# Block sums of the second layer on split float32r operands, with a fourth lane and a reordered tail

A Trainium2 kernel in raw Bass, reviewed for correctness before it was run.

## The reference

~~~python
import numpy as np
import jax
import jax.numpy as jnp
def _softmax(x, axis=-1):
    return jax.nn.softmax(x, axis=axis)
def _gelu(x):
    return jax.nn.gelu(x, approximate=True)
def _silu(x):
    return jax.nn.silu(x)
def _sigmoid(x):
    return jax.nn.sigmoid(x)
def _layernorm(x, axis=-1, eps=1e-05):
    m = jnp.mean(x, axis=axis, keepdims=True)
    v = jnp.var(x, axis=axis, keepdims=True)
    return (x - m) / jnp.sqrt(v + eps)
def _scatter_add(tgt, idx, src, axis=0):
    return tgt.at[idx].add(src)
def _segment_sum(src, seg, n):
    return jax.ops.segment_sum(src, seg, n)
kernel_name = 'mk_cond_resid_d2_seqx_r4_969e3c'
def setup_inputs(seed: int=0):
    np.random.seed(seed)
    _w = jnp.asarray
    def _rec_inputs():
        import jax
        import jax.numpy as jnp
        _rk = jax.random.key(seed)
        x = -0.0005207 + 1.001 * jax.random.normal(jax.random.fold_in(_rk, 1), (2, 1024, 256), jnp.float32)
        _lenS = 1024 - jax.random.randint(jax.random.fold_in(_rk, 7), (2,), 0, max(1, 1024 // 4) + 1, jnp.int32)
        _lenS2 = 1024 - jax.random.randint(jax.random.fold_in(_rk, 8), (2,), 0, max(1, 1024 // 4) + 1, jnp.int32)
        fside_Bx8_0 = jax.random.uniform(jax.random.fold_in(_rk, 11), (2, 8), jnp.float32, 0.0, 0.556406)
        condB_sharedgateprob = jax.random.uniform(jax.random.fold_in(_rk, 12), (2,), jnp.float32, 0.0, 0.794948)
        itok_B_0_2 = jax.random.randint(jax.random.fold_in(_rk, 13), (2,), 0, 3, jnp.int32)
        return (x, fside_Bx8_0, condB_sharedgateprob, itok_B_0_2)
    x, fside_Bx8_0, condB_sharedgateprob, itok_B_0_2 = _rec_inputs()
    def _L0_cond_setup():
        import jax, jax.numpy as jnp
        import numpy as np
        E, B, S, D, F = (8, 2, 256, 256, 1024)
        key = jax.random.key(seed)
        ks = jax.random.split(key, 9)
        sc_d = 1.0 / np.sqrt(D)
        sc_f = 1.0 / np.sqrt(F)
        hidden_states = jax.random.normal(ks[0], (B, S, D), dtype=jnp.float32)
        gating_probs = jax.nn.softmax(jax.random.normal(ks[1], (B, E), dtype=jnp.float32), axis=-1)
        shared_gate_prob = jax.nn.sigmoid(jax.random.normal(ks[2], (B, 1), dtype=jnp.float32))
        Wg = jax.random.normal(ks[3], (E, D, F), dtype=jnp.float32) * sc_d
        Wu = jax.random.normal(ks[4], (E, D, F), dtype=jnp.float32) * sc_d
        Wd = jax.random.normal(ks[5], (E, F, D), dtype=jnp.float32) * sc_f
        Sg = jax.random.normal(ks[6], (D, F), dtype=jnp.float32) * sc_d
        Su = jax.random.normal(ks[7], (D, F), dtype=jnp.float32) * sc_d
        Sd = jax.random.normal(ks[8], (F, D), dtype=jnp.float32) * sc_f
        return {'hidden_states': hidden_states, 'gating_probs': gating_probs, 'shared_gate_prob': shared_gate_prob, 'Wg': Wg, 'Wu': Wu, 'Wd': Wd, 'Sg': Sg, 'Su': Su, 'Sd': Sd}
    _L0_cond_all = _L0_cond_setup()
    _L0_cond_in = {k: v for k, v in _L0_cond_all.items() if k in ('Wg', 'Wu', 'Wd', 'Sg', 'Su', 'Sd')}
    del _L0_cond_all
    def _L1_cond_setup():
        import jax, jax.numpy as jnp
        import numpy as np
        NEG_INF = -1e+30
        key = jax.random.key(seed)
        k1, k2, k3, k4, k5 = jax.random.split(key, 5)
        B, S, D, A = (16, 256, 256, 64)
        hidden = jax.random.normal(k1, (B, S, D), dtype=jnp.float32)
        W1 = jax.random.normal(k2, (D, A), dtype=jnp.float32) / np.sqrt(D)
        b1 = jax.random.normal(k3, (A,), dtype=jnp.float32) * 0.01
        v = jax.random.normal(k4, (A,), dtype=jnp.float32) / np.sqrt(A)
        prompt_type_ids = jax.random.randint(k5, (B,), 0, 3, dtype=jnp.int32)
        return {'hidden': hidden, 'W1': W1, 'b1': b1, 'v': v, 'prompt_type_ids': prompt_type_ids}
    _L1_cond_all = _L1_cond_setup()
    _L1_cond_in = {k: v for k, v in _L1_cond_all.items() if k in ('W1', 'b1', 'v')}
    del _L1_cond_all
    return {'x': x, 'fside_Bx8_0': fside_Bx8_0, 'condB_sharedgateprob': condB_sharedgateprob, 'itok_B_0_2': itok_B_0_2, 'L0_cond_Wg': _L0_cond_in['Wg'], 'L0_cond_Wu': _L0_cond_in['Wu'], 'L0_cond_Wd': _L0_cond_in['Wd'], 'L0_cond_Sg': _L0_cond_in['Sg'], 'L0_cond_Su': _L0_cond_in['Su'], 'L0_cond_Sd': _L0_cond_in['Sd'], 'L1_cond_W1': _L1_cond_in['W1'], 'L1_cond_b1': _L1_cond_in['b1'], 'L1_cond_v': _L1_cond_in['v']}
def reference(x, fside_Bx8_0, condB_sharedgateprob, itok_B_0_2, L0_cond_Wg, L0_cond_Wu, L0_cond_Wd, L0_cond_Sg, L0_cond_Su, L0_cond_Sd, L1_cond_W1, L1_cond_b1, L1_cond_v):
    import jax
    import jax.numpy as jnp
    def _L0_cond_ref(hidden_states, gating_probs, shared_gate_prob, Wg, Wu, Wd, Sg, Su, Sd):
        import jax, jax.numpy as jnp
        import numpy as np
        E, B, S, D, F = (8, 2, 256, 256, 1024)
        h = hidden_states
        g = jnp.einsum('bsd,edf->ebsf', h, Wg)
        u = jnp.einsum('bsd,edf->ebsf', h, Wu)
        expert_outs = jnp.einsum('ebsf,efd->ebsd', jax.nn.silu(g) * u, Wd)
        expert_output = jnp.einsum('be,ebsd->bsd', gating_probs, expert_outs)
        shared = jnp.einsum('bsf,fd->bsd', jax.nn.silu(h @ Sg) * (h @ Su), Sd)
        sg = shared_gate_prob[:, :, None]
        return (1.0 - sg) * expert_output + sg * shared
    def _L1_cond_ref(hidden, W1, b1, v, prompt_type_ids):
        import jax, jax.numpy as jnp
        import numpy as np
        NEG_INF = -1e+30
        B, S, D = hidden.shape
        attn_in = jnp.tanh(jnp.einsum('bsd,da->bsa', hidden, W1) + b1)
        scores = jnp.einsum('bsa,a->bs', attn_in, v)
        idx = jnp.arange(S)
        j = idx[:, None]
        l = idx[None, :]
        prefix_m = l <= j
        postfix_m = l >= j
        cloze_m = l != j
        pt = prompt_type_ids[:, None, None]
        mask = jnp.where(pt == 0, prefix_m[None], jnp.where(pt == 1, postfix_m[None], cloze_m[None]))
        masked_scores = jnp.where(mask, scores[:, None, :], NEG_INF)
        p = jax.nn.softmax(masked_scores, axis=-1)
        cnt = jnp.sum(mask, axis=-1).astype(hidden.dtype)
        pooled = jnp.einsum('bjl,bld->bjd', p, hidden) / cnt[..., None]
        return pooled
    x = x + _L0_cond_ref(x, fside_Bx8_0, condB_sharedgateprob[:, None], L0_cond_Wg, L0_cond_Wu, L0_cond_Wd, L0_cond_Sg, L0_cond_Su, L0_cond_Sd)
    x = x + _L1_cond_ref(x, L1_cond_W1, L1_cond_b1, L1_cond_v, itok_B_0_2)
    return x
_drawn_inputs = setup_inputs
def setup_inputs(seed=0):
    import zlib
    import numpy as np
    out = dict(_drawn_inputs(seed))
    spreads = {}
    factors = {'L1_cond_W1': 19.605, 'L1_cond_b1': 64.0, 'L1_cond_v': 38.561}
    for name, (base, spread) in spreads.items():
        noise = np.random.default_rng([zlib.crc32(name.encode()), seed]).standard_normal(out[name].shape)
        drawn = base * np.exp(spread * noise) if base else spread * noise
        out[name] = jnp.asarray(drawn.astype(out[name].dtype))
    for name, factor in factors.items():
        out[name] = (out[name] * factor).astype(out[name].dtype)
    return out
~~~

## The kernel before

This version passed the check below.

Parts that the change does not touch are left out, as marked.

~~~python
from contextlib import ExitStack
from math import prod
import concourse.bass as bass
from concourse import mybir
F32 = mybir.dt.float32
F32R = mybir.dt.float32r
I32 = mybir.dt.int32
ALU = mybir.AluOpType
ACT = mybir.ActivationFunctionType
AX_X = mybir.AxisListType.X
P = 128
BANK = 512
NEG_INF = -1e30
XQ = {1: 0, 2: 1, 7: 2, 6: 3, 4: 4, 5: 5, 3: 6}
WQ = {1: 0, 2: 1, 3: 2, 5: 3, 7: 4, 6: 5, 4: 6}
NP = 7
def cond_resid_kernel(nc, x, fside, shared_gate, prompt_type, Wg, Wu, Wd, Sg, Su, Sd, W1, b1, v, out):
    B, S, D = x.shape
    E, _, F = Wg.shape
    A = W1.shape[1]
    KD = D // P
    NT = S // BANK
    NJ = S // P
    NEXP = E + 1
    FT = F // P
    CHUNK = 4
    FIRST = 8
    LAST = 12
    PAIR = 2
    LAG = 2
    HB = LAG + 1
    RING = 6
    RAWS = 2
    JB = BANK // D
    NB = NJ // JB
    PIECE = 2
    XA = D + 2
    LANES = (0, 32, 64)
    LANE = 32
    tiles = [(e, f) for e in range(NEXP) for f in range(FT)]
    uses, groups, turn_of = [], [], {}
    def turn(b, numbers):
        for k, n in enumerate(numbers):
            turn_of.setdefault(n, k)
            groups.append((b, n, k == 0, k == len(numbers) - 1))
    while tiles:
        size = FIRST if not uses else LAST if len(tiles) == LAST else CHUNK
# ... lines 48 to 52 left out
    NU, NG = len(uses), len(groups)
# ... lines 54 to 68 left out
    with ExitStack() as ctx:
        base = (nc.sbuf_base + 511) // 512 * 512
        cursor = [base]
        def place(name, shape, dt, offset):
            return nc.alloc_sbuf_tensor_at(name, shape, dt, offset=offset)
        def sb(name, shape, dt=F32):
# ... lines 75 to 77 left out
        def bank(name):
            return ctx.enter_context(nc.psum_tensor(name, [P, BANK], F32))
        def banks(name, n):
            return ctx.enter_context(nc.psum_tensor(name, [P, n, BANK], F32))
        def sem(name):
            return ctx.enter_context(nc.semaphore(name))
        xT = sb("xT", [P, B, KD, S])
        l1_at = []
        xs_hi, xs_lo = [], []
        for b in range(B):
            l1_at.append(cursor[0])
            xs_hi.append(sb(f"xs_hi{b}", [P, NP, BANK], F32R))
            xs_lo.append(sb(f"xs_lo{b}", [P, NP, BANK], F32R))
            cursor[0] = l1_at[b] + 5 * S * 4 + (NJ * XA * 4 + 511) // 512 * 512 + S * 4
        s_tmp = [place(f"s_tmp{n}", [P, BANK], F32, l1_at[n // 2] + (2 * NP + n % 2) * BANK * 4) for n in range(4)]
        raw = sb("raw", [P, RAWS, 8, PAIR * P])
        raw_d = sb("raw_d", [P, RAWS, PAIR, D])
        wd_hi = sb("wd_hi", [P, RING, D], F32R)
        wd_lo = sb("wd_lo", [P, RING, D], F32R)
        wq_hi = sb("wq_hi", [P, RING // 2, NP, P], F32R)
        wq_lo = sb("wq_lo", [P, RING // 2, NP, P], F32R)
        x_at = cursor[0]
        wq_hi2 = sb("wq_hi2", [P, RING // 2, NP, P], F32R)
        wq_lo2 = sb("wq_lo2", [P, RING // 2, NP, P], F32R)
        x_nat = place("x_nat", [P, B, NJ, D], F32, x_at)
        silu0 = sb("silu0", [P, 2, BANK])
        silu1 = sb("silu1", [P, BANK])
        p7_sb = sb("p7_sb", [P, BANK])
        v_part = sb("v_part", [P, BANK])
# ... lines 107 to 153 left out
        cnt = sb("cnt", [P, B, NJ])
        score_col = sb("score_col", [P, B, P])
        blk_max = sb("blk_max", [P, B])
        blk_max_diag = sb("blk_max_diag", [NJ, B, NJ])
        blk_arg = sb("blk_arg", [P, B, NJ])
        carry_max = sb("carry_max", [P, B])
        carry_bias = sb("carry_bias", [P, B, NJ])
        blk_mask_to = sb("blk_mask_to", [P, B, NJ])
        e_blk = sb("e_blk", [P, B, NJ])
        blk_sum = sb("blk_sum", [P, B, XA], F32R)
        den = sb("den", [P, B, NJ])
        rden = sb("rden", [P, B, NJ])
        assert cursor[0] <= nc.sbuf_usable_end
        attnT, carry, carry_r, x1, probT, neg_max, e_diag = [], [], [], [], [], [], []
        row, row_self, row_before, row_after, neg, neg_r = [], [], [], [], [], []
        for b in range(B):
            at = l1_at[b]
            probT.append(place(f"probT{b}", [P, NJ, P], F32, at))
            at += S * 4
            neg_max.append(place(f"neg_max{b}", [2 * LANE, NJ, P], F32R, at))
            carry_r.append(place(f"carry_r{b}", [P, S], F32R, at))
            at += S * 4
            e_diag.append(place(f"e_diag{b}", [P, NJ, P], F32, at))
            at += S * 4
            attnT.append(place(f"attnT{b}", [P, BANK], F32, at))
            at += BANK * 4
            carry.append(place(f"carry{b}", [P, S], F32, at))
            at += S * 4
            for name, where in (("row", row), ("row_self", row_self), ("row_before", row_before),
                                ("row_after", row_after), ("neg", neg)):
                where.append(place(f"{name}{b}", [P, P], F32, at))
                at += P * 4
            neg_r.append(place(f"neg_r{b}", [2 * LANE, P], F32R, at))
            at += P * 4
            x1.append(place(f"x1_{b}", [P, NJ, XA], F32, at))
            assert at + NJ * XA * 4 <= l1_at[b] + 5 * S * 4 + (NJ * XA * 4 + 511) // 512 * 512 + S * 4
        acc_of = [banks(f"acc_of{t}", KD) for t in range(NT)]
        acc = [[acc_of[t][:, d, :] for t in range(NT)] for d in range(KD)]
        g_ps = bank("g_ps")
        e_ps = bank("e_ps")
        v_both = banks("v_both", 2)
        v_ps = [v_both[:, i, :] for i in range(2)]
        x_loaded = [[sem(f"x_loaded{b}{i}") for i in range(NJ // PIECE)] for b in range(B)]
        gates_loaded = sem("gates_loaded")
        l1_loaded = sem("l1_loaded")
        ones_ready = sem("ones_ready")
# ... lines 200 to 234 left out
        h_hi_done = [sem(f"h_hi_done{t}") for t in range(NT)]
        h_split = [sem(f"h_split{t}") for t in range(NT)]
        down_done = [sem(f"down_done{t}") for t in range(NT)]
        acc_read = [sem(f"acc_read{t}") for t in range(NT)]
        attn_done = sem("attn_done")
        tanh_done = sem("tanh_done")
        x1_done = sem("x1_done")
        x1_copied = sem("x1_copied")
        x1_ones = sem("x1_ones")
        col_done = sem("col_done")
        col_ready = sem("col_ready")
        row_done = sem("row_done")
        row_copied = sem("row_copied")
        row_edges = sem("row_edges")
        blk_done = sem("blk_done")
        max_done = sem("max_done")
        max_copied = sem("max_copied")
        dve_l1 = sem("dve_l1")
        e_done = sem("e_done")
# ... lines 254 to 263 left out
        stored = sem("stored")
        DVE_L1 = {}
        def dve_steps(b, *names):
            for name in names:
                DVE_L1[name, b] = len(DVE_L1) + 1
        HEAD = 2
        BLOCKS = ("blkmax", "diag", "before", "after")
        JOINS = ("bias", "max1", "max2")
        CARRIED = ("carg", "earg", "cmax")
        EDIAG = tuple(f"ediag{at}" for at in LANES)
        MAXIMA = ("neg", "negr", "negl", "neg0", "neg1")
        dve_steps(0, *BLOCKS, *CARRIED, *JOINS, *MAXIMA[:4], "parg0", "neg1", "parg1", *EDIAG)
        dve_steps(1, *BLOCKS, *JOINS, *CARRIED, *MAXIMA, "parg0", "parg1", *EDIAG)
        dve_steps(0, *(f"{n}{j}" for j in range(0, NJ, HEAD) for n in ("den", "rden")))
        dve_steps(1, *(f"{n}{j}" for j in range(0, NJ, HEAD) for n in ("den", "rden")))
        L1_AT = end_of_b[0] + LAG + 1
        X1 = [[e_ps, g_ps, g_ps, e_ps], [g_ps, v_ps[1], g_ps, e_ps]]
        COL = e_ps[:, 0:NJ]
        ROW = [ps[:, 0:P] for ps in (g_ps, acc[0][NT - 1])]
        BLK = [ps[:, 0:NJ] for ps in (e_ps, acc[1][NT - 1])]
        MAXB = [[e_ps, e_ps], [acc[d][NT - 1] for d in range(KD)]]
        SUM = [ps[:, 0:XA] for ps in (v_ps[0], g_ps)]
        POOLED_PAIR = [acc_of[0], v_both]
        POOLED = [acc[0][0], acc[1][0], *v_ps]
        def weights(n):
            hi, lo = (wq_hi, wq_lo) if n % RING < RING // 2 else (wq_hi2, wq_lo2)
            return hi[:, n % RING % (RING // 2)], lo[:, n % RING % (RING // 2)]
        CONST_STEPS = 2 * NT + 2 + 4 + 2 + 1 + 3 + 1 + 1 + 1 + 1 + 6 + 3 + 3 + B * (2 + 4 + 6 + 3)
        SQ = {5: 0, 7: 1, 6: 2, 3: 3}
        BLOCK = {1: (0, 0), 2: (0, 1), 4: (1, 1)}
        ROUNDED = ((1, 2, 4, 7, 6, 5, 3), (1, 2, 7, 6, 4, 5, 3))
        COPIED = (1, 4, 2)
        def sum_of(b, q):
            if b == 0:
                return {7: acc[0][1], 5: v_ps[1], 6: acc[0][0], 3: acc[1][0]}[q][:]
            return s_tmp[SQ[q]][:]
        def x_source(b, q):
# ... lines 301 to 317 left out
        def load_d(queue, m):
            e, f = uses[m * PAIR]
            d = Wd[e] if e < E else Sd
            queue.dma_start(raw_d[:, m % RAWS, :, :],
                            d[f * P:(f + PAIR) * P, :].rearrange("(j p) d -> p j d", p=P)).then_inc(staged_d[m % RAWS], 16)
        def load_x(queue, b, i):
            queue.dma_start(x_nat[:, b, i * PIECE:(i + 1) * PIECE, :], x_dram[b, i]).then_inc(x_loaded[b][i], 16)
        @block.sync
        def _(sp):
# ... lines 327 to 333 left out
            load_gu(sp, 1)
            sp.dma_start(probs[:], fside.unsqueeze(0).broadcast_to([P, B, E])).then_inc(gates_loaded, 16)
            sp.dma_start(sg[:], shared_gate.unsqueeze(0).broadcast_to([P, B])).then_inc(gates_loaded, 16)
            load_d(sp, 0)
            for i in range(NJ // PIECE):
                load_x(sp, 1, i)
            load_d(sp, 1)
            sp.dma_start(ptype_i[:], prompt_type.unsqueeze(0).broadcast_to([P, B])).then_inc(l1_loaded, 16)
            sp.dma_start(W1_sb[:, :, A:2 * A], W1.rearrange("(k p) a -> p k a", p=P)).then_inc(l1_loaded, 16)
            for t in range(NT):
# ... lines 344 to 356 left out
        def _(pool):
# ... lines 358 to 461 left out
            def make_gates():
                pool.wait_ge(gates_loaded, 2 * 16)
                nc.gpsimd.tensor_scalar(sg_rest[:], sg[:], -1.0, 1.0, ALU.mult, ALU.add).then_inc(gate_step, 1)
                nc.gpsimd.tensor_copy(gates[:, :, E:NEXP], sg[:].unsqueeze(2)).then_inc(gate_step, 1)
                pool.wait_ge(gate_step, 2)
                nc.gpsimd.tensor_tensor(gates[:, :, 0:E], probs[:], sg_rest[:].unsqueeze(2).broadcast_to([P, B, E]),
                                        ALU.mult).then_inc(gate_step, 1)
            EXTRA = {13: constants, 17: flags, 21: lambda: masks(0), 25: lambda: masks(1)}
            combine_pair(0)
            for n in range(NU):
# ... lines 472 to 478 left out
                if n == 0:
                    hi, lo = weights(PAIR)
                    pool.wait_ge(gu_hi_done, PAIR + 1)
                    pool.wait_ge(gu_split, PAIR)
                    nc.gpsimd.tensor_tensor(lo[:], raw[:, 1, 1:8, 0:P], hi[:].bitcast(F32), ALU.subtract).then_inc(gu_split, 1)
            assert steps[0] == CONST_STEPS
            def rest_carry(b, n):
                half, rows = slice(n * BANK, (n + 1) * BANK), slice(LANES[2], LANES[2] + LANE)
                pool.wait_ge(carry_rounded, b * NT + n + 1)
                nc.gpsimd.tensor_tensor(carry_r[b][rows, half], carry[b][rows, half],
                                        carry_r[b][rows, half].bitcast(F32), ALU.subtract).then_inc(carry_done, 1)
            for b in range(B):
                pool.wait_ge(p_done[3], end_of_b[b] + 1)
                nc.gpsimd.memset(x1[b][:, :, D:XA], 1.0).then_inc(x1_ones, 1)
                nc.gpsimd.memset(e_diag[b][:], 0.0).then_inc(diag_zeroed, 1)
            pool.wait_ge(d_split, NU)
            pool.wait_ge(x1_ones, B)
            pool.wait_ge(diag_zeroed, B)
            for b in range(B):
                for n in range(NT):
                    if b * NT + n:
                        pool.wait_ge(carry_done, b * NT + n)
                    rest_carry(b, n)
        @block.scalar
        def _(act):
            load_x(act, 0, 1)
            load_w(act, 0, Wg, (0,), slice(1, 3), first_g)
            load_w(act, 0, Wu, (0,), slice(0, 4, 3), first_u)
            act.wait_ge(ones_ready, 2)
            nc.scalar.activation(warm[:], zero[:], ACT.Silu).then_inc(warm_done, 1)
            def copy_xT(b, *blocks):
                for t, k in blocks:
                    act.wait_ge(xT_done, (b * NT + t) * KD + k + 1)
                    nc.scalar.activation(xT[:, b, k, t * BANK:(t + 1) * BANK], acc[k][t][:],
                                         ACT.Copy).then_inc(xT_copied, 1)
            def round_x(b, q):
                if q in SQ:
                    act.wait_ge(s_done[b], SQ[q] + 1)
                elif b == 0:
                    act.wait_ge(xT_done, BLOCK[q][0] * KD + BLOCK[q][1] + 1)
                nc.scalar.activation(xs_hi[b][:, XQ[q], :], x_source(b, q), ACT.Copy).then_inc(xs_hi_done[b], 1)
            def round_w(n):
                act.wait_ge(t_step, 3 * (n // PAIR + 2 if n >= PAIR else n + 1))
                if n >= RING:
                    act.wait_ge(p_done[3], final_group[n - RING] + 1)
                elif n >= RING // 2:
                    act.wait_ge(xT_done, B * KD * NT)
                s, j = n // PAIR % RAWS, n % PAIR
                part = slice(2 if n == 1 else 0, NP)
                nc.scalar.activation(weights(n)[0][:, part, :], raw[:, s, 1 + part.start:8, j * P:(j + 1) * P],
                                     ACT.Copy).then_inc(gu_hi_done, 1)
            def seed(i):
                act.wait_ge(p_done[1], i + 1)
                if i >= 2:
                    act.wait_ge(h_split[0], i - 1)
                elif i == 1:
                    act.wait_ge(xs_split[0], XQ[5] + 1)
                nc.scalar.activation(v_ps[i % 2][:], g_ps[:], ACT.Copy).then_inc(seeded, 1)
            def gate_first(i):
                act.wait_ge(p_done[2], i + 1)
                if i >= 2:
                    act.wait_ge(h_done[0], i - 1)
                nc.scalar.activation(silu0[:, i % 2, :], g_ps[:], ACT.Silu).then_inc(silu0_done, 1)
            def keep_p7(i):
                act.wait_ge(p_done[7], i + 1)
                if i:
                    act.wait_ge(up1_done, i)
                nc.scalar.activation(p7_sb[:], e_ps[:], ACT.Copy).then_inc(p7_copied, 1)
            def keep_v(i):
                act.wait_ge(p_done[6], i + 1)
                if i:
                    act.wait_ge(gate1_done, i)
                nc.scalar.activation(v_part[:], v_ps[i % 2][:], ACT.Copy).then_inc(v_copied, 1)
            def gate_second(i):
                act.wait_ge(gate1_done, i + 1)
# ... lines 554 to 556 left out
            def round_h(t, i):
                act.wait_ge(h_done[t], i + 1)
                if i >= HB:
                    act.wait_ge(down_done[t], i - HB + 1)
                nc.scalar.activation(h_hi[t][:, i % HB, :], h_of(t, i), ACT.Copy).then_inc(h_hi_done[t], 1)
            def tanh(b):
                act.wait_ge(attn_done, b + 1)
                nc.scalar.activation(attnT[b][:], e_ps[:], ACT.Tanh, bias=b1_sb[:, 0:1]).then_inc(tanh_done, 1)
            def copy_col(b):
                act.wait_ge(col_done, b + 1)
                n = len(LANES)
                nc.scalar.activation(score_col[:, b, 0:n * LANE].rearrange("p (n j) -> p n j", j=LANE)[:, :, 0:NJ],
                                     COL.unsqueeze(1).broadcast_to([P, n, NJ]), ACT.Copy).then_inc(col_ready, 1)
            def copy_row(b):
                act.wait_ge(row_done, b + 1)
                nc.scalar.activation(row[b][:], ROW[b], ACT.Copy).then_inc(row_copied, 1)
                nc.scalar.activation(row_self[b][:], ROW[b], ACT.Identity,
                                     bias=f_self[:, b:b + 1]).then_inc(row_copied, 1)
            def copy_max(n):
                act.wait_ge(max_done, n + 1)
                nc.scalar.activation(carry[0][:, n * BANK:(n + 1) * BANK], MAXB[0][n][:],
                                     ACT.Copy).then_inc(max_copied, 1)
            def copy_x1(b, *banks):
                for n in banks:
                    act.wait_ge(x1_done, b * NB + n + 1)
                    nc.scalar.activation(x1[b][:, n * JB:(n + 1) * JB, 0:D],
                                         X1[b][n][:].rearrange("p (j d) -> p j d", d=D),
                                         ACT.Copy).then_inc(x1_copied, 1)
            def exp_blocks(b):
                act.wait_ge(dve_l1, DVE_L1["earg", b])
                nc.scalar.activation(e_blk[:, b, :], e_blk[:, b, :], ACT.Exp).then_inc(e_done, 1)
            def copy_sum(b):
                act.wait_ge(sum_done, b + 1)
                nc.scalar.activation(blk_sum[:, b, :], SUM[b], ACT.Copy).then_inc(sum_rounded, 1)
            def exp_carry(b, blocks):
                act.wait_ge(dve_l1, DVE_L1["bias", b])
                for j in blocks:
                    n, at = j * P // BANK, slice(j * P % BANK, j * P % BANK + P)
                    src = carry[b][:, j * P:(j + 1) * P]
                    if b == 0:
                        act.wait_ge(max_copied, n + 1)
                    else:
                        act.wait_ge(dve_l1, DVE_L1[f"parg{n}", b])
                        src = MAXB[b][n][:, at]
                    nc.scalar.activation(carry[b][:, j * P:(j + 1) * P], src, ACT.Exp,
                                         bias=carry_bias[:, b, j:j + 1]).then_inc(carry_exp, 1)
            def round_carry(b, n):
                half = slice(n * BANK, (n + 1) * BANK)
                act.wait_ge(carry_exp, b * NJ + (n + 1) * BANK // P)
                act.wait_ge(max_done, (b + 1) * NT)
                nc.scalar.activation(carry_r[b][:, half], carry[b][:, half], ACT.Copy).then_inc(carry_rounded, 1)
            def exp_probs(b, blocks):
                act.wait_ge(col_ready, b + 1)
                for j in blocks:
                    act.wait_ge(dve_l1, DVE_L1[f"parg{j * P // BANK}", b])
                    nc.scalar.activation(probT[b][:, j, :], probT[b][:, j, :], ACT.Exp,
                                         bias=score_col[:, b, j:j + 1]).then_inc(prob_done, 1)
# ... lines 614 to 639 left out
            act.wait_ge(staged_g[0], 16)
            nc.scalar.activation(weights(1)[0][:, 0:2, :], raw[:, 0, 1:3, P:PAIR * P], ACT.Copy).then_inc(gu1_hi_done, 1)
            gate_first(0)
            round_x(0, 6)
# ... lines 644 to 681 left out
            exp_carry(0, range(NJ))
            for n in range(NT):
                round_carry(0, n)
            exp_probs(0, range(NJ))
            tanh(1)
            copy_x1(1, 0)
            copy_col(1)
            copy_row(1)
            copy_x1(1, 1)
            exp_blocks(1)
            copy_sum(0)
            copy_x1(1, 2, 3)
            halves = [range(n * BANK // P, (n + 1) * BANK // P) for n in range(NT)]
            for blocks in halves:
                exp_probs(1, blocks)
            exp_carry(1, halves[0])
            round_carry(1, 0)
            exp_carry(1, halves[1])
            round_carry(1, 1)
            copy_sum(1)
        @block.vector
        def _(dve):
            nc.vector.memset(blank[:].bitcast(F32), 0.0).then_inc(blank_ready, 1)
            def half_of(b, t, k):
                return xT[:, b, k, t * BANK:(t + 1) * BANK]
            def combine_x(b, q):
                a11, a12, a21, a22 = (half_of(b, t, k) for t in range(NT) for k in range(KD))
                if b:
                    dve.wait_ge(xs_split[0], NP)
                dst = sum_of(b, q)
                if q == 5:
# ... lines 713 to 724 left out
            def rest_x(b, q):
# ... lines 726 to 728 left out
                nc.vector.tensor_tensor(xs_lo[b][:, XQ[q], :], x_source(b, q),
                                        xs_hi[b][:, XQ[q], :].bitcast(F32), ALU.subtract).then_inc(xs_split[b], 1)
            def rest_w(n):
                dve.wait_ge(gu_hi_done, n + 1)
                if n == PAIR + 1:
                    dve.wait_ge(gu_split, n)
                hi, lo = weights(n)
                s, j = n // PAIR % RAWS, n % PAIR
                part = slice(2 if n == 1 else 0, NP)
                nc.vector.tensor_tensor(lo[:, part, :], raw[:, s, 1 + part.start:8, j * P:(j + 1) * P],
                                        hi[:, part, :].bitcast(F32), ALU.subtract).then_inc(gu_split, 1)
            rest_x(0, 1)
            rest_x(0, 2)
# ... lines 742 to 853 left out
                k, rows = BANK // P, 2 * LANE
                step_done(f"neg{n}", b, nc.vector.tensor_tensor(
                    neg_max[b][:, n * k:(n + 1) * k, :],
                    neg_r[b][:].bitcast(F32).unsqueeze(1).broadcast_to([rows, k, P]),
                    blk_same[0:rows, n * k:(n + 1) * k].unsqueeze(2).broadcast_to([rows, k, P]), ALU.mult))
            def prob_args(b, n):
                dve.wait_ge(max_done, b * NT + n + 1)
                if b == 0:
                    dve.wait_ge(max_copied, n + 1)
                k = BANK // P
                step_done(f"parg{n}", b, nc.vector.tensor_tensor(
                    probT[b][:, n * k:(n + 1) * k, :], MAXB[b][n][:].rearrange("p (j q) -> p j q", q=P),
                    mask[:, b, :].unsqueeze(1).broadcast_to([P, k, P]), ALU.add))
            def block_weights(b):
                dve.wait_ge(e_done, b + 1)
                dve.wait_ge(diag_zeroed, b + 1)
                for at in LANES:
                    step_done(f"ediag{at}", b, nc.vector.tensor_tensor(
                        e_diag[b][:, :, at:at + NJ], e_blk[:, b, :].unsqueeze(2).broadcast_to([P, NJ, NJ]), eye[:],
                        ALU.mult))
            def rest_sum(b):
                rows = slice(LANES[1], LANES[1] + LANE)
                dve.wait_ge(sum_rounded, b + 1)
                nc.vector.tensor_tensor(blk_sum[rows, b, :], SUM[b][rows, :], blk_sum[rows, b, :].bitcast(F32),
                                        ALU.subtract).then_inc(sum_copied, 1)
            def finish(b, blocks):
                for j in blocks[::HEAD]:
                    n, two = b * NJ + j, slice(j, j + HEAD)
                    pair = POOLED_PAIR[n // HEAD % len(POOLED_PAIR)]
                    dve.wait_ge(pool_done, n + HEAD)
                    step_done(f"den{j}", b, nc.vector.tensor_tensor(den[:, b, two], pair[:, :, D], cnt[:, b, two],
                                                                    ALU.mult))
# ... lines 886 to 888 left out
                    for i in range(HEAD):
                        nc.vector.scalar_tensor_tensor(out=x_nat[:, b, j + i, :], in0=pair[:, i, 0:D],
                                                       scalar=rden[:, b, j + i:j + i + 1], in1=x1[b][:, j + i, 0:D],
                                                       op0=ALU.mult, op1=ALU.add).then_inc(out_done, 1)
            def second_layer(k):
                if k == 1:
                    dve.wait_ge(const_step, CONST_STEPS)
                    block_maxima(0)
                elif k == 2:
# ... lines 898 to 929 left out
                rest_h(1, i)
                rest_h(0, i)
                second_layer(i - L1_AT)
                if i == 2:
                    dve.wait_ge(xT_copied, len(BLOCK) + KD * NT)
                for q in COMBINE_X1.get(i, ()):
                    combine_x(1, q)
                for q in REST_X1.get(i, ()):
                    rest_x(1, q)
            block_weights(0)
            add_acc(0, NG - 1)
            add_acc(1, NG - 1)
            block_maxima(1)
            maxima_beside(1)
            max_joins(1)
            carried_maxima(1)
            negative_maxima(1)
            for n in range(NT):
                spread_out(1, n)
            rest_sum(0)
            for n in range(NT):
                prob_args(1, n)
            block_weights(1)
            finish(0, range(6))
            rest_sum(1)
            finish(0, range(6, NJ))
            finish(1, range(NJ))
        @block.tensor
        def _(pe):
            def transpose_x(b, *halves):
                n = NJ // NT
                for t in halves:
                    for k in range(KD):
                        for j in range(n):
                            if k == 0 and j % PIECE == 0:
                                pe.wait_ge(x_loaded[b][(t * n + j) // PIECE], 16)
                            mm = nc.tensor.transpose(acc[k][t][:, j * P:(j + 1) * P],
                                                     x_nat[:, b, t * n + j, k * P:(k + 1) * P], ident[:])
                        mm.then_inc(xT_done, 1)
            def keep_busy(n, *banks):
                for k in range(n):
# ... lines 971 to 975 left out
            def product(q, i, ps, start):
# ... lines 977 to 980 left out
                three_pass(ps[:], hi[:, WQ[q], :], lo[:, WQ[q], :], xs_hi[b][:, XQ[q], :], xs_lo[b][:, XQ[q], :],
                           start, True).then_inc(p_done[q], 1)
            def gate_start(i):
                n = groups[i][1]
# ... lines 985 to 988 left out
                elif i == first_group[n]:
                    pe.wait_ge(gu_split, n + 1)
                if i:
                    pe.wait_ge(silu0_done, i)
# ... lines 993 to 998 left out
            def p7(i):
                if i < 2:
                    pe.wait_ge(gu_split, i + 1)
                if i:
                    pe.wait_ge(gate1_done, i)
# ... lines 1004 to 1017 left out
            def down(t, i):
# ... lines 1019 to 1026 left out
                for d in range(KD):
                    cols = slice(d * P, (d + 1) * P)
                    mm = three_pass(acc[d][t][:], wd_hi[:, n % RING, cols], wd_lo[:, n % RING, cols],
                                    h_hi[t][:, i % HB, :], h_lo[t][:, i % HB, :], first, end)
                mm.then_inc(down_done[t], 1)
            def attn(b):
                for t in range(NT):
                    pe.wait_ge(acc_read[t], KD * acc_of_b[b])
                    for k in range(KD):
                        mm = nc.tensor.matmul(e_ps[:], W1_sb[:, k, (1 - t) * A:(1 - t) * A + P],
                                              xT[:, b, k, t * BANK:(t + 1) * BANK], start=t == 0 and k == 0,
                                              stop=t == NT - 1 and k == KD - 1, skip_group_check=True)
                mm.then_inc(attn_done, 1)
            def score_cols(b):
                pe.wait_ge(tanh_done, b + 1)
                n = NJ // NT
                for j in range(n):
                    mm = nc.tensor.matmul(COL[:, j::n], attnT[b][:, j * P:(j + 1) * P], v_sb[:], start=True, stop=True)
                mm.then_inc(col_done, 1)
            def score_rows(b):
                pe.wait_ge(col_ready, b + 1)
                nc.tensor.transpose(ROW[b], score_col[:, b, :], ident[:]).then_inc(row_done, 1)
            def spread_blocks(b):
                pe.wait_ge(dve_l1, DVE_L1["diag", b])
                nc.tensor.matmul(BLK[b], ones[0:NJ, :], blk_max_diag[:, b, :], start=True,
                                 stop=True).then_inc(blk_done, 1)
            def spread_maxima(b, n):
                pe.wait_ge(dve_l1, DVE_L1[f"neg{n}", b])
                nc.tensor.matmul(MAXB[b][n][:], ones[0:2 * LANE, :].bitcast(F32R),
                                 neg_max[b][:, n * BANK // P:(n + 1) * BANK // P, :],
                                 start=True, stop=True).then_inc(max_done, 1)
            def transpose_x1(b, *banks):
                for n in banks:
                    if b == 0 and n >= 2:
                        pe.wait_ge(x1_copied, n - 1)
                    elif n == 2:
                        pe.wait_ge(x1_copied, NB + 1)
                    elif n == 3:
                        pe.wait_ge(col_ready, B)
                    for j in range(JB):
                        for k in range(KD):
                            tok = (n * JB + j) * P
                            mm = nc.tensor.transpose(X1[b][n][:, j * D + k * P:j * D + (k + 1) * P],
                                                     xT[:, b, k, tok:tok + P], ident[:])
                    mm.then_inc(x1_done, 1)
            def block_sums(b, blocks):
                pe.wait_ge(dve_l1, DVE_L1[EDIAG[-1], b])
                pe.wait_ge(x1_copied, NB * (b + 1))
                pe.wait_ge(x1_ones, b + 1)
                for j in blocks:
                    mm = nc.tensor.matmul(SUM[b], e_diag[b][:, j, :], x1[b][:, j, 0:XA],
                                          start=j == 0, stop=j == NJ - 1, skip_group_check=True)
                if NJ - 1 in blocks:
                    mm.then_inc(sum_done, 1)
            def pool_probs(b, blocks):
                for j in blocks:
                    n = b * NJ + j
                    if n == 2:
                        pe.wait_ge(sum_copied, 1)
                    elif n == 3:
                        pe.wait_ge(x1_copied, NB + 2)
                    elif n >= len(POOLED):
                        pe.wait_ge(out_done, n - len(POOLED) + 1)
                    pe.wait_ge(x1_copied, b * NB + j * P * NB // S + 1)
                    pe.wait_ge(x1_ones, b + 1)
                    pe.wait_ge(prob_done, n + 1)
                    nc.tensor.matmul(POOLED[n % len(POOLED)][:, 0:XA], probT[b][:, j, :], x1[b][:, j, 0:XA],
                                     start=True, stop=False, skip_group_check=True)
            def pool_carries(b, blocks):
                pe.wait_ge(sum_copied, b + 1)
                for j in blocks:
                    n = b * NJ + j
                    pe.wait_ge(carry_done, b * NT + j * P // BANK + 1)
                    nc.tensor.matmul(POOLED[n % len(POOLED)][:, 0:XA], carry_r[b][:, j * P:(j + 1) * P],
                                     blk_sum[:, b, :], start=False, stop=True, skip_group_check=True).then_inc(pool_done, 1)
            bank_users = {L1_AT: ((tanh_done, 1), None),
                          L1_AT + 1: ((col_ready, 1), (row_copied, 2)),
# ... lines 1104 to 1143 left out
            for i in range(NG):
                if i == L1_AT:
                    pe.wait_ge(const_step, CONST_STEPS)
                p4(i)
                if i + 1 < NG:
# ... lines 1149 to 1155 left out
                if i == 0:
                    pe.wait_ge(xs_split[0], NP)
                    pe.wait_ge(xT_own, 1)
                    transpose_x(1, *range(NT))
# ... lines 1160 to 1165 left out
                    down(1, i - LAG)
            for t in range(NT):
                down(t, NG - LAG)
            for t in range(NT):
                down(t, NG - 1)
            attn(1)
            pe.wait_ge(h_split[0], NG)
            transpose_x1(1, 0, 1)
            score_cols(1)
            block_sums(0, range(1))
            score_rows(1)
            block_sums(0, range(1, 4))
            spread_blocks(1)
            block_sums(0, range(4, NJ))
            transpose_x1(1, 2, 3)
            pool_probs(0, range(1))
            pe.wait_ge(row_copied, 2 * B)
            spread_maxima(1, 0)
            pool_probs(0, range(1, 2))
            pe.wait_ge(dve_l1, DVE_L1["earg", 1])
            spread_maxima(1, 1)
            pool_carries(0, range(2))
            pool_probs(0, range(2, 4))
            pool_carries(0, range(2, 4))
            block_sums(1, range(3))
            pool_probs(0, range(4, 6))
            pool_carries(0, range(4, 6))
            block_sums(1, range(3, NJ))
            pool_probs(0, range(6, NJ))
            pool_carries(0, range(6, NJ))
            for j in range(0, NJ, HEAD):
                pool_probs(1, range(j, j + HEAD))
                pool_carries(1, range(j, j + HEAD))
_INS = ["x", "fside_Bx8_0", "condB_sharedgateprob", "itok_B_0_2", "L0_cond_Wg", "L0_cond_Wu", "L0_cond_Wd",
        "L0_cond_Sg", "L0_cond_Su", "L0_cond_Sd", "L1_cond_W1", "L1_cond_b1", "L1_cond_v"]
def kernel(**inputs):
# ... lines 1202 to 1206 left out
    for name in _INS:
        a = np.ascontiguousarray(inputs[name])
        arrays[f"in_{name}"] = a
        args.append(nc.dram_tensor(f"in_{name}", a.shape, mybir.dt.from_np(a.dtype), kind="ExternalInput").ap())
    args.append(nc.dram_tensor("out_x", inputs["x"].shape, F32, kind="ExternalOutput").ap())
# ... lines 1212 to 1214 left out
~~~

## The change

The block sums of the second layer were plain float32 matmuls. This version splits `x1` into `x1_hi` and `x1_lo`, rounds the block weights to float32r, and puts their remainder in a fourth lane at partition 96, so the sums become float32r matmuls without losing precision. The split copies live in the weight staging buffers, which are dead by then. The tail on ACT, DVE and PE is reordered so that the carry exponentials come before the probability arguments and the last sums start earlier.

~~~diff
--- before.py
+++ after.py
@@ -34,9 +34,9 @@
     JB = BANK // D
     NB = NJ // JB
     PIECE = 2
     XA = D + 2
-    LANES = (0, 32, 64)
+    LANES = (0, 32, 64, 96)
     LANE = 32
     tiles = [(e, f) for e in range(NEXP) for f in range(FT)]
     uses, groups, turn_of = [], [], {}
     def turn(b, numbers):
@@ -89,12 +89,14 @@
             xs_hi.append(sb(f"xs_hi{b}", [P, NP, BANK], F32R))
             xs_lo.append(sb(f"xs_lo{b}", [P, NP, BANK], F32R))
             cursor[0] = l1_at[b] + 5 * S * 4 + (NJ * XA * 4 + 511) // 512 * 512 + S * 4
         s_tmp = [place(f"s_tmp{n}", [P, BANK], F32, l1_at[n // 2] + (2 * NP + n % 2) * BANK * 4) for n in range(4)]
+        raw_at = cursor[0]
         raw = sb("raw", [P, RAWS, 8, PAIR * P])
         raw_d = sb("raw_d", [P, RAWS, PAIR, D])
         wd_hi = sb("wd_hi", [P, RING, D], F32R)
         wd_lo = sb("wd_lo", [P, RING, D], F32R)
+        wq_at = cursor[0]
         wq_hi = sb("wq_hi", [P, RING // 2, NP, P], F32R)
         wq_lo = sb("wq_lo", [P, RING // 2, NP, P], F32R)
         x_at = cursor[0]
         wq_hi2 = sb("wq_hi2", [P, RING // 2, NP, P], F32R)
@@ -159,8 +161,9 @@
         carry_max = sb("carry_max", [P, B])
         carry_bias = sb("carry_bias", [P, B, NJ])
         blk_mask_to = sb("blk_mask_to", [P, B, NJ])
         e_blk = sb("e_blk", [P, B, NJ])
+        e_rest = sb("e_rest", [P, NJ, NJ])
         blk_sum = sb("blk_sum", [P, B, XA], F32R)
         den = sb("den", [P, B, NJ])
         rden = sb("rden", [P, B, NJ])
         assert cursor[0] <= nc.sbuf_usable_end
@@ -172,9 +175,9 @@
             at += S * 4
             neg_max.append(place(f"neg_max{b}", [2 * LANE, NJ, P], F32R, at))
             carry_r.append(place(f"carry_r{b}", [P, S], F32R, at))
             at += S * 4
-            e_diag.append(place(f"e_diag{b}", [P, NJ, P], F32, at))
+            e_diag.append(place(f"e_diag{b}", [P, NJ, P], F32R, at))
             at += S * 4
             attnT.append(place(f"attnT{b}", [P, BANK], F32, at))
             at += BANK * 4
             carry.append(place(f"carry{b}", [P, S], F32, at))
@@ -186,8 +189,14 @@
             neg_r.append(place(f"neg_r{b}", [2 * LANE, P], F32R, at))
             at += P * 4
             x1.append(place(f"x1_{b}", [P, NJ, XA], F32, at))
             assert at + NJ * XA * 4 <= l1_at[b] + 5 * S * 4 + (NJ * XA * 4 + 511) // 512 * 512 + S * 4
+        x1_bytes = (NJ * XA * 4 + 511) // 512 * 512
+        assert 2 * x1_bytes <= RAWS * PAIR * (8 * P + D) * 4
+        assert x1_bytes <= RING // 2 * NP * P * 4
+        x1_hi = [place(f"x1_hi{b}", [P, NJ, XA], F32R, at) for b, at in enumerate((raw_at, wq_at))]
+        x1_lo = [place(f"x1_lo{b}", [P, NJ, XA], F32R, at)
+                 for b, at in enumerate((raw_at + x1_bytes, wq_at + RING // 2 * NP * P * 4))]
         acc_of = [banks(f"acc_of{t}", KD) for t in range(NT)]
         acc = [[acc_of[t][:, d, :] for t in range(NT)] for d in range(KD)]
         g_ps = bank("g_ps")
         e_ps = bank("e_ps")
@@ -240,8 +249,10 @@
         tanh_done = sem("tanh_done")
         x1_done = sem("x1_done")
         x1_copied = sem("x1_copied")
         x1_ones = sem("x1_ones")
+        x1_rounded = [sem(f"x1_rounded{b}") for b in range(B)]
+        x1_split = sem("x1_split")
         col_done = sem("col_done")
         col_ready = sem("col_ready")
         row_done = sem("row_done")
         row_copied = sem("row_copied")
@@ -269,14 +280,19 @@
         HEAD = 2
         BLOCKS = ("blkmax", "diag", "before", "after")
         JOINS = ("bias", "max1", "max2")
         CARRIED = ("carg", "earg", "cmax")
-        EDIAG = tuple(f"ediag{at}" for at in LANES)
+        EDIAG = ("ediag0", "ediag32", "ediag64", "erest", "ediag96")
         MAXIMA = ("neg", "negr", "negl", "neg0", "neg1")
         dve_steps(0, *BLOCKS, *CARRIED, *JOINS, *MAXIMA[:4], "parg0", "neg1", "parg1", *EDIAG)
-        dve_steps(1, *BLOCKS, *JOINS, *CARRIED, *MAXIMA, "parg0", "parg1", *EDIAG)
-        dve_steps(0, *(f"{n}{j}" for j in range(0, NJ, HEAD) for n in ("den", "rden")))
-        dve_steps(1, *(f"{n}{j}" for j in range(0, NJ, HEAD) for n in ("den", "rden")))
+        dve_steps(1, *BLOCKS, *JOINS, *CARRIED, *MAXIMA, *EDIAG)
+        FINISHED = tuple(tuple(f"{n}{j}" for n in ("den", "rden")) for j in range(0, NJ, HEAD))
+        dve_steps(0, *FINISHED[0])
+        dve_steps(1, "parg0", "parg1")
+        for names in FINISHED[1:]:
+            dve_steps(0, *names)
+        for names in FINISHED:
+            dve_steps(1, *names)
         L1_AT = end_of_b[0] + LAG + 1
         X1 = [[e_ps, g_ps, g_ps, e_ps], [g_ps, v_ps[1], g_ps, e_ps]]
         COL = e_ps[:, 0:NJ]
         ROW = [ps[:, 0:P] for ps in (g_ps, acc[0][NT - 1])]
@@ -287,9 +303,9 @@
         POOLED = [acc[0][0], acc[1][0], *v_ps]
         def weights(n):
             hi, lo = (wq_hi, wq_lo) if n % RING < RING // 2 else (wq_hi2, wq_lo2)
             return hi[:, n % RING % (RING // 2)], lo[:, n % RING % (RING // 2)]
-        CONST_STEPS = 2 * NT + 2 + 4 + 2 + 1 + 3 + 1 + 1 + 1 + 1 + 6 + 3 + 3 + B * (2 + 4 + 6 + 3)
+        CONST_STEPS = 1 + 2 * NT + 2 + 4 + 2 + 1 + 3 + 1 + 1 + 1 + 1 + 6 + 3 + 3 + B * (2 + 4 + 6 + 3)
         SQ = {5: 0, 7: 1, 6: 2, 3: 3}
         BLOCK = {1: (0, 0), 2: (0, 1), 4: (1, 1)}
         ROUNDED = ((1, 2, 4, 7, 6, 5, 3), (1, 2, 7, 6, 4, 5, 3))
         COPIED = (1, 4, 2)
@@ -486,20 +502,47 @@
                 half, rows = slice(n * BANK, (n + 1) * BANK), slice(LANES[2], LANES[2] + LANE)
                 pool.wait_ge(carry_rounded, b * NT + n + 1)
                 nc.gpsimd.tensor_tensor(carry_r[b][rows, half], carry[b][rows, half],
                                         carry_r[b][rows, half].bitcast(F32), ALU.subtract).then_inc(carry_done, 1)
+            def rest_x1(b, n):
+                two = slice(n * JB, (n + 1) * JB)
+                pool.wait_ge(x1_rounded[b], n + 1)
+                nc.gpsimd.tensor_tensor(x1_lo[b][:, two, 0:D], x1[b][:, two, 0:D],
+                                        x1_hi[b][:, two, 0:D].bitcast(F32), ALU.subtract).then_inc(x1_split, 1)
+            def split_x1():
+                pool.wait_ge(x1_copied, NB)
+                for n in range(NB):
+                    two = slice(n * JB, (n + 1) * JB)
+                    nc.gpsimd.tensor_tensor(x1_hi[0][:, two, 0:D], x1[0][:, two, 0:D],
+                                            zero[:, 0:1].unsqueeze(2).broadcast_to([P, JB, D]),
+                                            ALU.add).then_inc(x1_rounded[0], 1)
+                    rest_x1(0, n)
             for b in range(B):
                 pool.wait_ge(p_done[3], end_of_b[b] + 1)
+                if b == 0:
+                    pool.wait_ge(gu_split, NU)
+                    pool.wait_ge(d_split, NU)
                 nc.gpsimd.memset(x1[b][:, :, D:XA], 1.0).then_inc(x1_ones, 1)
-                nc.gpsimd.memset(e_diag[b][:], 0.0).then_inc(diag_zeroed, 1)
+                nc.gpsimd.memset(x1_hi[b][:, :, D:XA].bitcast(F32), 1.0).then_inc(x1_ones, 1)
+                nc.gpsimd.memset(x1_lo[b][:, :, D:XA].bitcast(F32), 0.0).then_inc(x1_ones, 1)
+                nc.gpsimd.memset(e_diag[b][:].bitcast(F32), 0.0).then_inc(diag_zeroed, 1)
+                if b == 0:
+                    split_x1()
             pool.wait_ge(d_split, NU)
-            pool.wait_ge(x1_ones, B)
+            pool.wait_ge(x1_ones, 3 * B)
+            pool.wait_ge(x1_split, NB)
             pool.wait_ge(diag_zeroed, B)
             for b in range(B):
                 for n in range(NT):
                     if b * NT + n:
                         pool.wait_ge(carry_done, b * NT + n)
                     rest_carry(b, n)
+                if b == 0:
+                    pool.wait_ge(carry_done, NT)
+                    for n in range(NB):
+                        pool.wait_ge(x1_copied, NB + n + 1)
+                        rest_x1(1, n)
+                    pool.wait_ge(x1_split, B * NB)
         @block.scalar
         def _(act):
             load_x(act, 0, 1)
             load_w(act, 0, Wg, (0,), slice(1, 3), first_g)
@@ -578,8 +621,13 @@
                                      ACT.Copy).then_inc(max_copied, 1)
             def copy_x1(b, *banks):
                 for n in banks:
                     act.wait_ge(x1_done, b * NB + n + 1)
+                    if b:
+                        act.wait_ge(p_done[3], NG)
+                        nc.scalar.activation(x1_hi[b][:, n * JB:(n + 1) * JB, 0:D],
+                                             X1[b][n][:].rearrange("p (j d) -> p j d", d=D),
+                                             ACT.Copy).then_inc(x1_rounded[b], 1)
                     nc.scalar.activation(x1[b][:, n * JB:(n + 1) * JB, 0:D],
                                          X1[b][n][:].rearrange("p (j d) -> p j d", d=D),
                                          ACT.Copy).then_inc(x1_copied, 1)
             def exp_blocks(b):
@@ -595,9 +643,9 @@
                     src = carry[b][:, j * P:(j + 1) * P]
                     if b == 0:
                         act.wait_ge(max_copied, n + 1)
                     else:
-                        act.wait_ge(dve_l1, DVE_L1[f"parg{n}", b])
+                        act.wait_ge(max_done, b * NT + n + 1)
                         src = MAXB[b][n][:, at]
                     nc.scalar.activation(carry[b][:, j * P:(j + 1) * P], src, ACT.Exp,
                                          bias=carry_bias[:, b, j:j + 1]).then_inc(carry_exp, 1)
             def round_carry(b, n):
@@ -687,18 +735,17 @@
             copy_x1(1, 0)
             copy_col(1)
             copy_row(1)
             copy_x1(1, 1)
-            exp_blocks(1)
             copy_sum(0)
             copy_x1(1, 2, 3)
+            exp_blocks(1)
             halves = [range(n * BANK // P, (n + 1) * BANK // P) for n in range(NT)]
             for blocks in halves:
-                exp_probs(1, blocks)
-            exp_carry(1, halves[0])
-            round_carry(1, 0)
-            exp_carry(1, halves[1])
-            round_carry(1, 1)
+                exp_carry(1, blocks)
+            for n in range(NT):
+                round_carry(1, n)
+                exp_probs(1, halves[n])
             copy_sum(1)
         @block.vector
         def _(dve):
             nc.vector.memset(blank[:].bitcast(F32), 0.0).then_inc(blank_ready, 1)
@@ -859,19 +906,28 @@
             def prob_args(b, n):
                 dve.wait_ge(max_done, b * NT + n + 1)
                 if b == 0:
                     dve.wait_ge(max_copied, n + 1)
+                else:
+                    dve.wait_ge(carry_exp, b * NJ + (n + 1) * BANK // P)
                 k = BANK // P
                 step_done(f"parg{n}", b, nc.vector.tensor_tensor(
                     probT[b][:, n * k:(n + 1) * k, :], MAXB[b][n][:].rearrange("p (j q) -> p j q", q=P),
                     mask[:, b, :].unsqueeze(1).broadcast_to([P, k, P]), ALU.add))
             def block_weights(b):
                 dve.wait_ge(e_done, b + 1)
                 dve.wait_ge(diag_zeroed, b + 1)
-                for at in LANES:
-                    step_done(f"ediag{at}", b, nc.vector.tensor_tensor(
-                        e_diag[b][:, :, at:at + NJ], e_blk[:, b, :].unsqueeze(2).broadcast_to([P, NJ, NJ]), eye[:],
-                        ALU.mult))
+                e_all = e_blk[:, b, :].unsqueeze(2).broadcast_to([P, NJ, NJ])
+                for at in LANES[:3]:
+                    step_done(f"ediag{at}", b, nc.vector.tensor_tensor(e_diag[b][:, :, at:at + NJ], e_all, eye[:],
+                                                                       ALU.mult))
+                after_step("ediag0", b)
+                step_done("erest", b, nc.vector.tensor_tensor(e_rest[:], e_all, e_diag[b][:, :, 0:NJ].bitcast(F32),
+                                                              ALU.subtract))
+                after_step("erest", b)
+                at = LANES[3]
+                step_done(f"ediag{at}", b, nc.vector.tensor_tensor(e_diag[b][:, :, at:at + NJ], e_rest[:], eye[:],
+                                                                   ALU.mult))
             def rest_sum(b):
                 rows = slice(LANES[1], LANES[1] + LANE)
                 dve.wait_ge(sum_rounded, b + 1)
                 nc.vector.tensor_tensor(blk_sum[rows, b, :], SUM[b][rows, :], blk_sum[rows, b, :].bitcast(F32),
@@ -935,23 +991,24 @@
                 for q in COMBINE_X1.get(i, ()):
                     combine_x(1, q)
                 for q in REST_X1.get(i, ()):
                     rest_x(1, q)
-            block_weights(0)
             add_acc(0, NG - 1)
             add_acc(1, NG - 1)
+            block_weights(0)
             block_maxima(1)
             maxima_beside(1)
             max_joins(1)
+            rest_sum(0)
             carried_maxima(1)
             negative_maxima(1)
             for n in range(NT):
                 spread_out(1, n)
-            rest_sum(0)
+            block_weights(1)
+            finish(0, range(HEAD))
             for n in range(NT):
                 prob_args(1, n)
-            block_weights(1)
-            finish(0, range(6))
+            finish(0, range(HEAD, 6))
             rest_sum(1)
             finish(0, range(6, NJ))
             finish(1, range(NJ))
         @block.tensor
@@ -1070,13 +1127,16 @@
                                                      xT[:, b, k, tok:tok + P], ident[:])
                     mm.then_inc(x1_done, 1)
             def block_sums(b, blocks):
                 pe.wait_ge(dve_l1, DVE_L1[EDIAG[-1], b])
-                pe.wait_ge(x1_copied, NB * (b + 1))
-                pe.wait_ge(x1_ones, b + 1)
+                pe.wait_ge(x1_ones, 3 * (b + 1))
                 for j in blocks:
-                    mm = nc.tensor.matmul(SUM[b], e_diag[b][:, j, :], x1[b][:, j, 0:XA],
-                                          start=j == 0, stop=j == NJ - 1, skip_group_check=True)
+                    if j % JB == 0:
+                        pe.wait_ge(x1_split, b * NB + j // JB + 1)
+                    for x_part in (x1_hi[b], x1_lo[b]):
+                        mm = nc.tensor.matmul(SUM[b], e_diag[b][:, j, :], x_part[:, j, :],
+                                              start=j == 0 and x_part is x1_hi[b],
+                                              stop=j == NJ - 1 and x_part is x1_lo[b], skip_group_check=True)
                 if NJ - 1 in blocks:
                     mm.then_inc(sum_done, 1)
             def pool_probs(b, blocks):
                 for j in blocks:
@@ -1087,9 +1147,9 @@
                         pe.wait_ge(x1_copied, NB + 2)
                     elif n >= len(POOLED):
                         pe.wait_ge(out_done, n - len(POOLED) + 1)
                     pe.wait_ge(x1_copied, b * NB + j * P * NB // S + 1)
-                    pe.wait_ge(x1_ones, b + 1)
+                    pe.wait_ge(x1_ones, 3 * (b + 1))
                     pe.wait_ge(prob_done, n + 1)
                     nc.tensor.matmul(POOLED[n % len(POOLED)][:, 0:XA], probT[b][:, j, :], x1[b][:, j, 0:XA],
                                      start=True, stop=False, skip_group_check=True)
             def pool_carries(b, blocks):
@@ -1171,23 +1231,21 @@
             attn(1)
             pe.wait_ge(h_split[0], NG)
             transpose_x1(1, 0, 1)
             score_cols(1)
-            block_sums(0, range(1))
+            block_sums(0, range(2))
             score_rows(1)
-            block_sums(0, range(1, 4))
+            block_sums(0, range(2, NJ))
             spread_blocks(1)
-            block_sums(0, range(4, NJ))
             transpose_x1(1, 2, 3)
-            pool_probs(0, range(1))
-            pe.wait_ge(row_copied, 2 * B)
-            spread_maxima(1, 0)
-            pool_probs(0, range(1, 2))
-            pe.wait_ge(dve_l1, DVE_L1["earg", 1])
-            spread_maxima(1, 1)
+            pool_probs(0, range(2))
             pool_carries(0, range(2))
             pool_probs(0, range(2, 4))
             pool_carries(0, range(2, 4))
+            pe.wait_ge(row_copied, 2 * B)
+            spread_maxima(1, 0)
+            pe.wait_ge(dve_l1, DVE_L1["earg", 1])
+            spread_maxima(1, 1)
             block_sums(1, range(3))
             pool_probs(0, range(4, 6))
             pool_carries(0, range(4, 6))
             block_sums(1, range(3, NJ))
~~~

## The check

The check is the build for the chip, then a run in the instruction-level simulator with its race detector on. The run must end, and the outputs must be finite and agree with the reference within bounds. The ways it can end:

A. it passes
B. a data race: two accesses to the same memory (SBUF, PSUM or DRAM) that nothing orders, a PSUM bank conflict among them
C. a semaphore race: a wait that different increments can meet, or an increment or clear that is not ordered with a wait and can change what the wait sees
D. deadlock or hang: instructions wait on each other for ever, whether the build finds the cycle, the simulator stops, or the run times out
E. NaN or inf turns up in an output or on the way
F. wrong values: finite, but they differ from the reference by more than the check allows
G. a read of memory that was never written or still holds another tile's data, or an access out of bounds
H. the build refuses the kernel: no space, an operand or instruction that the hardware rules do not allow, or a check of the builder such as low-precision accumulation
I. the chip stops the program with an error

## The review, before the run

**Reused memory.** `x1_bytes` is 8·258·4 = 8256, rounded to 8704.
- `x1_hi[0]` and `x1_lo[0]` need 17408 of the 20480 bytes of `raw` plus `raw_d`. Pool first waits for `gu_split >= NU` and `d_split >= NU`. Each `rest_w` follows `gu_hi_done`, so ACT's reads of `raw` are covered too.
- `x1_hi[1]` and `x1_lo[1]` sit in `wq_hi` and `wq_lo`, 10752 bytes each, and end below `x_at`. Pool waits for `p_done[3]` = `end_of_b[1] + 1`, and ACT for `p_done[3] >= NG`. `round_w` already treats that product as the last reader of a weight slot.

**Split chain.**
- Batch 0: `x1_copied >= NB`, Pool rounds (`x1_rounded[0]`), Pool subtracts (`x1_split`).
- Batch 1: ACT rounds (`x1_rounded[1]`), then copies (`x1_copied`), then Pool subtracts.
- `x1_split` reaches 4, then 8. PE asks for `b * NB + j // JB + 1`, at most 4 and 8.
- `x1_ones` gets three increments per batch, and PE asks for 3 and 6. Each of these semaphores has one incrementing engine.

**DVE numbering.** The new `dve_steps` order matches the program: batch 0 ends with EDIAG. Batch 1 runs BLOCKS, JOINS, CARRIED, MAXIMA, EDIAG. Then come den0/rden0 of batch 0, parg0/parg1 of batch 1, and the remaining `finish` steps. `erest` waits for `ediag0`, and `ediag96` waits for `erest`. Reuse of the single `e_rest` in batch 1 follows a wait on a later count.

**PSUM, the least trusted place.** `block_sums` dropped `pe.wait_ge(x1_copied, NB * (b + 1))`. `SUM[1]` is `g_ps`, which also holds `X1[1][2]`. `x1_split >= 5` proves only bank 0 of batch 1 copied, so it does not protect the reads of bank 2.

The protection is indirect. PE waits for `ediag96` of batch 1, DVE's `block_weights(1)` waits for `e_done >= 2`, and `exp_blocks(1)` now follows `copy_x1(1, 2, 3)` in ACT's queue. ACT is a strict FIFO in the Trainium skill's "PSUM — Partial Sum Buffer", so this holds if an increment covers earlier ACT work. The two reads per bank in `copy_x1(1, ...)` rely on the same property when PE waits only for `x1_copied`.

`MAXB[1]`: ACT reads first after `max_done`. DVE's `prob_args(1, n)` then waits for `carry_exp` 12 and 16, so the two engines do not read one bank together. `round_carry` still waits for `max_done` 4 before overwriting `neg_max`.

`v_ps[0]` is reused for n == 2 after `sum_copied` 1, and `v_ps[1]` for n == 3 after `x1_copied` 6.

**Deadlock.** `block_sums(0)` needs Pool's split and `block_weights(0)`; neither needs later PE work. `rest_sum(0)` needs `copy_sum(0)`, which ACT issues before `copy_x1(1, 2, 3)`. `exp_blocks(1)` needs `earg`, which follows `rest_sum(0)`. `finish(0, range(HEAD))` needs `pool_done` 2, which PE issues before `spread_maxima(1, 0)`. `rest_sum(1)` needs `copy_sum(1)`, which follows probabilities DVE has already prepared. No cycle found.

**Numerics.** Lanes 0, 32 and 64 sum the rounded weights. Lane 96 sums e minus its rounded value, and `carry_r` keeps the high part there. The result is hi·hi + hi·lo + lo·hi + hi·(sum of the weight remainder). The ones columns are 1.0 in `x1_hi` and 0.0 in `x1_lo`. `e_diag` is zeroed before use, and the accumulation starts once and stops once.

**Shapes.** `score_col` takes 4·32 = 128 columns, exactly its width. The moving size of 258 was already used with float32r in `pool_carries`.

**Not visible.** The partition masks must follow `LANES`; the `CONST_STEPS` increase of one fits one loop growing, and the assertion checks the count. `e_rest` adds at least 256 bytes under the SBUF assertion.

A 0.73, B 0.11, C 0.01, D 0.02, E 0.02, F 0.04, G 0.02, H 0.04, I 0.01

Forecast: A.

## The result

The version passed the check. It also gave the right result on a Trainium2 chip.

## Which parts matter

Each of these was run through the same check:

- the change without its part at lines 273 to 502 (from `EDIAG = tuple(f"ediag{at}" for at in LANES)`) of the kernel before: was refused by the build ("AssertionError:  /   line 1238, in kernel: cond_resid_kernel(nc, *args) /   line 367, in cond_resid_kernel: @block.gpsimd")
- the change without its part at lines 582 to 863 (from `nc.scalar.activation(x1[b][:, n * JB:(n + 1) * JB, 0:D],`) of the kernel before: deadlocked ("DeadlockException: Deadlock detected! / simulate(): machine quiescent with 14 timeline(s) still parked — deadlock: /   core 0 I-1263: parked on SemWait { wait: SyncWait { sync_type: semaphore, id: 173, ant_name: Some("x1_rounded1"), wait_mode: sem_ge_imm, wait_value: Some(1), wait_reg: None }, receive_overhead_ns: 35 }")
- the change without its part at lines 1074 to 1190 (from `pe.wait_ge(x1_copied, NB * (b + 1))`) of the kernel before: was refused by the build ("AssertionError: matmul: lhsT has dtype dt.float32r and rhs dt.float32; when either input is float32 or float32r both must have the same dtype (the compiler back end fails NEFF generation with NCC_IBIR034 "Mixing of 32-bit and non-32-bit Matmult inputs not supported"); tensor_copy one operand into a tile of the other's dtype /   line 1269, in kernel: cond_resid_kernel(nc, *args) /   line 1014, in cond_resid_kernel: @block.tensor")

## Why

The version passed the check and gave the right result on a Trainium2 chip. The single slips described below were not run alone; they follow from reading the code.

**`g_ps` under `SUM[1]`.** `g_ps` also holds `X1[1][2]`, and `block_sums` no longer waits for all of `x1_copied`. Its first wait on `x1_split` in batch 1 asks for 5, which proves only bank 0 copied.
- The order comes from the other wait, `pe.wait_ge(dve_l1, DVE_L1[EDIAG[-1], b])`. `block_weights(1)` waits for `e_done` 2, and `exp_blocks(1)` now stands after `copy_x1(1, 2, 3)` in ACT's program.
- Had `exp_blocks(1)` stood just before `copy_x1(1, 2, 3)`, after `copy_sum(0)`, no line shown would hold PE back until ACT had read bank 2. PE could then overwrite it (not run).
- In its old place, before `copy_sum(0)`, it would instead close a cycle. It waits for `earg` of batch 1, which by the call order DVE makes after `rest_sum(0)`, and `rest_sum(0)` waits for `copy_sum(0)` (not run alone).

**`MAXB[1]`.** Formerly DVE read these banks before ACT; now ACT reads first.
- `exp_carry` waits for `max_done`, and `prob_args` waits for `carry_exp` 8 + 4 = 12, then 16.
- Both ends had to change together. With the old `parg{n}` wait left on ACT, ACT would stand in `exp_carry(1)` waiting for DVE. DVE would stand in `prob_args(1, 0)` waiting for the 12 that only ACT raises (not run).

**Staging memory.**
- Each batch 0 copy holds 8256 bytes, padded to 8704. `raw` has 16384, so `x1_lo[0]`, which starts at 8704, runs 576 bytes into `raw_d`. Pool therefore needs `pool.wait_ge(gu_split, NU)` for `raw`; it also passes `pool.wait_ge(d_split, NU)`.
- In batch 1 the copies lie in `wq_hi` and `wq_lo`. There Pool and ACT wait for `p_done[3]`.

**Split chain.** ACT raises `x1_rounded[1]`, Pool waits for it in `rest_x1(1, n)`, and PE waits for `x1_split`.
- One run bears on this. In code order, Pool reaches `rest_x1(1, 0)` after its `rest_carry(0, n)` calls, and ACT would raise the semaphore in `copy_x1(1, 0)`, after `tanh(1)`.
- Without the ACT and DVE part that increment does not exist. The run deadlocked with a wait on `x1_rounded1` at value 1, the wait of `rest_x1(1, 0)`. The reasons for the other 13 parked timelines are not shown. That run also puts `exp_blocks(1)` back before `copy_sum(0)` while DVE's new order stays, so by the code it holds the cycle described above as well.

**Dtypes.** `e_diag` became float32r, so the moving operand must be float32r too. Without the PE part the build refused `lhsT has dtype dt.float32r and rhs dt.float32`.

**Constants.** Without the part that holds `CONST_STEPS`, the build failed an assertion in the gpsimd block. The message is bare. `assert steps[0] == CONST_STEPS` is the one such assertion shown there, and a fourth lane that adds one step would explain it. The constant code is left out, so this is likely rather than shown.

**Numerics.**
- On its diagonal, `e_rest` is e minus the rounded weight. Off it, `e_rest` holds plain e, which the product with `eye` removes.
- Rows 96 to 127 of `carry_r` keep the rounded carry, because `rest_carry` subtracts only from row 64 to 95. Lane 96 thus adds the rounded carry times the remainder sum, which the rounding of `e_diag` would otherwise lose.
- The `after_step` calls order DVE's own writes before its reads. In batch 1 the first one, on `ediag0`, also orders the reuse of `e_rest`, since its count lies past `ediag96` of batch 0.

**Not settled.** No run removed only the move of `exp_blocks(1)`, the `carry_exp` wait, the fourth lane or a staging wait. How much margin the comparison left is not shown.

## On a chip

The chip run shown gave the right result, so the pass and the chip agree here. The order on `g_ps` rests on ACT finishing its queue in order, which the Trainium skill's "PSUM — Partial Sum Buffer" supports with strict FIFO queues and increments that fire on completion. Whether other timings on a chip would expose a missing wait is not shown.

## The review in hindsight

The forecast of A was right. The step that decided it was naming `g_ps` as the least trusted place and not stopping at the dropped `x1_copied` wait. It counted that `x1_split >= 5` covers bank 0 only. It then followed `ediag96`, `e_done` and the new place of `exp_blocks(1)` back to the last read of `X1[1][2]`.

The memory sizes, the semaphore counts and the DVE numbering also hold on rereading. Its inference about `CONST_STEPS` fits the run with that part left out, which stopped at an assertion in the gpsimd block.

One gap is real but did not change the forecast. The deadlock paragraph does not mention the reversed pair of waits on `MAXB[1]`, where `exp_carry` gave up its `parg{n}` wait and `prob_args` gained a `carry_exp` wait. The review checked that pair for bank sharing only, and a swap that left the old wait on ACT would have been a cycle.

## What to carry to other kernels

When a wait is dropped, list every buffer and bank it protected, and find for each the wait that now does its work. When work is moved to a new semaphore, check that the producing engine raises it in every batch: here the run without the ACT and DVE part deadlocked with a wait parked on `x1_rounded1`. When one matmul operand becomes float32r, change the other with it, since the build refuses a mix with float32.
